# A change to a kernel

A Trainium2 kernel in raw Bass. Each change is traced through the code before it is run; then its result is given, and at the end why.

## The inputs

From the reference program:

~~~python
kernel_name = 'mk_adj_preln_d4_adj_r2_9ab509'
~~~

The reference program's inputs, by name, type and shape:

~~~text
x: float32 [128, 128, 256]
adj: float32 [128, 128, 128]
L0_gnn_W1: float32 [512, 256]
L0_gnn_b1: float32 [512]
L0_gnn_gamma: float32 [512]
L0_gnn_beta: float32 [512]
L0_gnn_W2: float32 [256, 512]
L0_gnn_b2: float32 [256]
L1_gnn_W: float32 [256, 256]
L1_gnn_b: float32 [256]
L2_gnn_w: float32 [256, 256]
L2_gnn_a: float32 [256]
L3_gnn_W1: float32 [256, 256]
L3_gnn_b1: float32 [256]
L3_gnn_W2: float32 [256, 256]
L3_gnn_b2: float32 [256]
L3_gnn_W3: float32 [256, 256]
L3_gnn_b3: float32 [256]
~~~

## The kernel

This version passes the check below.

~~~python
from contextlib import ExitStack
import concourse.bass as bass
from concourse import mybir
from concourse.alu_op_type import AluOpType as ALU
F32 = mybir.dt.float32
F32R = mybir.dt.float32r
ACT = mybir.ActivationFunctionType
P = 128
J = 2
STREAMS = ("A", "B", "C", "D")
LN_EPS = 1e-5
TINY = 1.1754944e-38
LEAK = 0.1
PERIOD = 88.0
PE_SLOTS = {
    "G": 5.35, "0U": 12.31, "0W": 15.06, "1U": 28.24, "1W": 29.30, "2U": 37.53, "2W": 47.58, "3S": 58.05,
    "3U": 67.04, "3W": 71.77, "4U": 79.22, "4W": 81.45, "5U": 88.19, "5W": 92.43, "6U": 94.56, "6W": 97.75}
ACT_SLOTS = {
    "B": 7.76, "G": 9.11, "H0": 19.41, "0U": 20.10, "SH": 27.67, "0W": 29.48, "0Z": 35.13, "1U": 38.55,
    "1W": 50.06, "2U": 50.52, "2W": 52.65, "2X": 62.96, "3T": 66.43, "R": 66.74, "3E": 70.56, "3U": 74.63,
    "3W": 85.75, "4U": 88.17, "4W": 94.08, "5U": 95.60, "5W": 104.13, "6U": 105.95}
DVE_SLOTS = {
    "T": 1.35, "X": 1.84, "TC": 2.52, "TB": 3.72, "XA": 3.92, "DA": 7.12, "DB": 7.63, "DC": 8.09, "DD": 16.85,
    "0U": 19.97, "0W": 24.84, "0S": 27.11, "0A": 27.54, "1U": 32.14, "1W": 36.20, "1S": 38.08, "1A": 40.42,
    "2U": 47.94, "2W": 50.48, "2S": 51.69, "2A": 52.99, "2N": 56.85, "2H": 56.91, "2L": 59.70, "3L": 66.92,
    "3R": 68.47, "3E": 68.78, "3U": 72.60, "3I": 73.27, "3J": 74.81, "3W": 75.32, "3S": 75.46, "3A": 78.04,
    "4U": 88.72, "5U": 93.48, "6U": 100.06, "6W": 107.35}
POOL_SLOTS = {
    "N0": 23.21, "DI": 32.53, "RX": 35.58, "RB": 43.38, "NZ": 46.54, "RH": 50.72, "AT": 51.59, "N1": 53.29,
    "2A": 68.84, "N2": 70.77, "2S": 75.24, "N3": 94.85, "X3": 99.95}
SP_SLOTS = {
    "F": -62.50, "W": -31.17, "X": -29.19, "D": -22.11, "R": -19.11, "T": 2.34, "O": 88.50}
def ordered(slots):
    entries = []
    for i, s in enumerate(STREAMS):
        for step, at in slots.items():
            at += i * PERIOD / len(STREAMS)
            entries.append((at % PERIOD, s, step, -int(at // PERIOD)))
    return [x[1:] for x in sorted(entries)]
PE_ORDER, ACT_ORDER, DVE_ORDER, POOL_ORDER, SP_ORDER = map(ordered, (PE_SLOTS, ACT_SLOTS, DVE_SLOTS, POOL_SLOTS, SP_SLOTS))
def program(nc, xs, adj_t, adj_r, w1t, w2t, l1w, l2w, l2wt, l3w1, l3w2, l3w3, cols, b1, b2, l1b, l3b1, l3b2, l3b3, out):
    GROUPS = xs.shape[0]
    D = l1w.shape[2]
    DC = D // P
    DH = w1t.shape[2]
    HC = DH // P
    with ExitStack() as ctx:
        def sb(name, shape, dt=F32):
            return ctx.enter_context(nc.sbuf_tensor(name, shape, dt))
        sems = {}
        PER_STREAM = ("x_loaded", "tf_loaded", "t_loaded", "r_loaded", "first_row_loaded", "diagonal_loaded", "stored")
        def sem(name, s=""):
            key = f"{name}_{s}" if name in PER_STREAM else name
            if key not in sems:
                sems[key] = ctx.enter_context(nc.semaphore(key))
            return sems[key]
        WIDTH = {"0W": (DC, DH), "1W": (HC, D), "2W": (DC, D), "3W": (DC, D), "4W": (DC, D), "5W": (DC, D), "6W": (DC, D)}
        W_STEPS = tuple(WIDTH)
        U_STEPS = tuple(f"{i}U" for i in range(7))
        WHI = {step: sb(f"WHI{step}", [P, *shape], F32R) for step, shape in WIDTH.items()}
        WLO = {step: sb(f"WLO{step}", [P, *shape], F32R) for step, shape in WIDTH.items()}
        COLS = sb("COLS", [P, 2 * HC + DC])
        GAMMA, BETA, ACOL = COLS[:, 0:HC], COLS[:, HC:2 * HC], COLS[:, 2 * HC:]
        B1 = sb("B1", [P, DH])
        B2, L1B, L3B1, L3B2, L3B3 = (sb(n, [P, D]) for n in ("B2", "L1B", "L3B1", "L3B2", "L3B3"))
        BIAS = {step: sb(f"BIAS{step}", [P, J, D], F32R) for step in ("4W", "5W")}
        SHARES = sb("SHARES", [P, P], F32R)
        BW = sb("BW", [P, D])
        WA = sb("WA", [P, D])
        SPREAD = sb("SPREAD", [P, HC + DC, P])
        IDENT = sb("IDENT", [P, P])
        IDENTR = sb("IDENTR", [P, P], F32R)
        OFFDIAG = sb("OFFDIAG", [P, P])
        ONES = sb("ONES", [P, P])
        JUNK = sb("JUNK", [P, J, P])
        MONE, MHALF, EIGHTH, EPS = (sb(n, [P, J]) for n in ("MONE", "MHALF", "EIGHTH", "EPS"))
        def per_stream(name, *shape, dt=F32):
            return {s: sb(f"{name}_{s}", [P, *shape], dt) for s in STREAMS}
        X = per_stream("X", J, D)
        T = per_stream("T", J, P)
        TF = per_stream("TF", J, P)
        R = per_stream("R", J, P)
        BHT = per_stream("BHT", J, P + 2)
        DIAG = per_stream("DIAG", J)
        HT = per_stream("HT", J, P)
        AT = per_stream("AT", J, P)
        G = per_stream("G", J, P + 2)
        GZ = per_stream("GZ", J, P)
        H = per_stream("H", J, D)
        H0 = per_stream("H0", J, D)
        UHI = per_stream("UHI", J * DH, dt=F32R)
        ULO = per_stream("ULO", J * DH, dt=F32R)
        Z = per_stream("Z", J, DH)
        RES = per_stream("RES", J, D)
        TMP = per_stream("TMP", J, D)
        AE = per_stream("AE", J, P)
        O = per_stream("O", J, D)
        BN = per_stream("BN", J, 6)
        MV = per_stream("MV", J, 2)
        LN = per_stream("LN", 4, J)
        VE, NMU, RSTD, NB = range(4)
        ST = per_stream("ST", 13, J)
        CNT, CNM, BE, DNM, DNI, DN, S2, DG1, DINV, SC, S8, RSR, RSA = range(13)
        RR = per_stream("RR", J)
        SHI = per_stream("SHI", J, dt=F32R)
        SLO = per_stream("SLO", J, dt=F32R)
        DNS, DGH = ({s: G[s][:, :, P + i] for s in STREAMS} for i in range(2))
        WIDE = [ctx.enter_context(nc.psum_tensor(f"WIDE{n}", [P, J, 512], F32)) for n in range(2)]
        BANK = [ctx.enter_context(nc.psum_tensor(f"BANK{n}", [P, 512], F32)) for n in range(4)]
        WIDE_STEPS = ("0W", "1U")
        WIDE_TURNS = [x for x in PE_ORDER if x[1] in WIDE_STEPS]
        BANK_TURNS = [x for x in PE_ORDER if x[1] not in WIDE_STEPS]
        def bank(s, step):
            turns, banks = (WIDE_TURNS, WIDE) if step in WIDE_STEPS else (BANK_TURNS, BANK)
            return banks[[x[:2] for x in turns].index((s, step)) % len(banks)]
        SETUP = WIDE[1 - [x[:2] for x in WIDE_TURNS].index(("A", "0W")) % 2]
        W1, W2, W2G = sb("W1", [P, DC, DH]), sb("W2", [P, HC, D]), sb("W2G", [P, HC, D])
        L2WT = TMP["D"]
        RAW = {"0W": W1, "1W": W2, "2W": O["A"], "3W": O["B"], "4W": O["C"], "5W": O["D"], "6W": RES["D"]}
        block = ctx.enter_context(nc.Block())
        def pair(a):
            return a.unsqueeze(1).to_broadcast([P, J, a.shape[-1]])
        def done_at(s, k):
            return len(STREAMS) * k + STREAMS.index(s) + 1
        LIVE = [(s, back) for s in STREAMS for back in (0, -1)]
        def run(eng, order, parts, setup={}, per_pass=(1,)):
            def values(k):
                return {(s, back): dict(dma=16 * (k + back + 1), v=[J * done_at(s, k + back) - J + j + 1 for j in range(J)],
                                        **{f"n{m}": m * done_at(s, k + back) for m in per_pass}) for s, back in LIVE}
            for s, step, back in order:
                if not back:
                    parts[step](s, values(0)[s, 0], 0)
                    if (s, step) in setup:
                        setup[s, step]()
            with eng.Fori(1, GROUPS) as k:
                loop = {(s, back): {f"n{m}": eng.snap(len(STREAMS) * m * k + m * done_at(s, back)) for m in per_pass}
                        for s, back in LIVE}
                dma = {back: eng.snap(16 * k + 16 * (back + 1)) for back in (0, -1)}
                for s, back in LIVE:
                    loop[s, back]["dma"] = dma[back]
                    loop[s, back]["v"] = [eng.snap(len(STREAMS) * J * k + J * done_at(s, back) - J + j + 1) for j in range(J)]
                for s, step, back in order:
                    parts[step](s, loop[s, back], loop)
            for s, step, back in order:
                if back:
                    parts[step](s, values(GROUPS)[s, back], GROUPS)
        @block.sync
        def _(sp):
            def load_x(s, group, n):
                if n is not None:
                    sp.wait_ge(sem("rest_x"), n)
                sp.dma_start(X[s][:, :, :], xs[group, STREAMS.index(s)]).then_inc(sem("x_loaded", s), 16)
            def load_front(s, group, n):
                if n is not None:
                    sp.wait_ge(sem("ht_ready"), n)
                sp.dma_start(TF[s][:, :, :], adj_t[group, STREAMS.index(s)]).then_inc(sem("tf_loaded", s), 16)
            def load_first_row(s, group, n):
                if n is not None:
                    sp.wait_ge(sem("pG"), n)
                sp.dma_start(BHT[s][:, :, P:P + 1], adj_t[group, STREAMS.index(s), :, :, 0:1], allow_slow_non_contiguous=True)\
                    .then_inc(sem("first_row_loaded", s), 16)
            def load_diagonal(s, group, n):
                if n is not None:
                    sp.wait_ge(sem("deg_ready"), n)
                rows = adj_r[group, STREAMS.index(s)]
                diagonal = bass.AP(rows.tensor, rows.offset, [[J * P + 1, P], [P, J], [1, 1]])
                sp.dma_start(DIAG[s][:, :].unsqueeze(2), diagonal, allow_slow_non_contiguous=True)\
                    .then_inc(sem("diagonal_loaded", s), 16)
            def load_r(s, group, n):
                if n is not None:
                    sp.wait_ge(sem("rr_ready"), n)
                sp.dma_start(R[s][:, :, :], adj_r[group, STREAMS.index(s)]).then_inc(sem("r_loaded", s), 16)
            def load_t(s, group, n):
                if n is not None:
                    sp.wait_ge(sem("p6U"), n)
                sp.dma_start(T[s][:, :, :], adj_t[group, STREAMS.index(s)]).then_inc(sem("t_loaded", s), 16)
            def load(s):
                for part in (load_front, load_x, load_first_row, load_diagonal):
                    part(s, 0, None)
            def load_rest(s):
                for part in (load_r, load_t):
                    part(s, 0, None)
            def store(s, group, n):
                sp.wait_ge(sem("c6W"), n)
                sp.dma_start(out[group, STREAMS.index(s)], O[s][:, :, :]).then_inc(sem("stored", s), 16)
            load("A")
            sp.dma_start(W1[:, :, :], w1t).then_inc(sem("w1_loaded"), 16)
            sp.dma_start(COLS[:, :], cols).then_inc(sem("cols_loaded"), 16)
            sp.dma_start(W2[:, :, :], w2t).then_inc(sem("w2_loaded"), 16)
            sp.dma_start(L2WT[:, :, :], l2wt).then_inc(sem("w2_loaded"), 16)
            for dst, src in ((B1, b1), (B2, b2), (L1B, l1b), (L3B1, l3b1), (L3B2, l3b2), (L3B3, l3b3)):
                sp.dma_start(dst[:, :], src.partition_broadcast(P)).then_inc(sem("bias_loaded"), 16)
            load_rest("A")
            load("B")
            for step, src in (("2W", l1w), ("3W", l2w), ("4W", l3w1), ("5W", l3w2), ("6W", l3w3)):
                sp.dma_start(RAW[step][:, :, :], src).then_inc(sem("weights_loaded"), 16)
            load_rest("B")
            for s in STREAMS[2:]:
                load(s)
                load_rest(s)
            parts = {"X": load_x, "F": load_front, "W": load_first_row, "D": load_diagonal, "R": load_r, "T": load_t, "O": store}
            def one_pass(k):
                for s, step, back in SP_ORDER:
                    if isinstance(k, int) and not (0 if step == "O" else 1) <= k + back < GROUPS:
                        continue
                    before = back if step == "O" else back - 1
                    n = len(STREAMS) * k + done_at(s, before)
                    if isinstance(k, int):
                        parts[step](s, k + back, n)
                    else:
                        parts[step](s, k + back, sp.snap(n))
            one_pass(0)
            with sp.Fori(1, GROUPS - 1) as k:
                one_pass(k)
            one_pass(GROUPS - 1)
            one_pass(GROUPS)
            for s in STREAMS:
                sp.wait_ge(sem("stored", s), 16 * (GROUPS + 1))
        @block.tensor
        def _(pe):
            def shifts():
                pe.wait_ge(sem("spread_ready"), 1)
                pe.wait_ge(sem("w2_loaded"), 32)
                for m in range(HC):
                    nc.tensor.matmul(SETUP[:, 0, 0:D], SPREAD[:, m, :], W2[:, m, :], start=(m == 0), stop=(m == HC - 1))
                for m in range(DC):
                    nc.tensor.matmul(SETUP[:, 0, D:2 * D], SPREAD[:, HC + m, :], L2WT[:, m, :], start=(m == 0),
                                     stop=(m == DC - 1))
                pe.wait_ge(sem("w2g_ready"), 1)
                for m in range(HC):
                    last = nc.tensor.matmul(SETUP[:, 1, 0:D], ONES[:, :], W2G[:, m, :], start=(m == 0), stop=(m == HC - 1))
                last.then_inc(sem("shift_products"), 1)
            FREED = {"G": "cG", "3S": "sums_done", **{step: f"l{step}" for step in U_STEPS}, **{step: f"c{step}" for step in W_STEPS}}
            FREED_BY = {"c0W": J, "l1U": J, "c1W": J, "c2W": J, "c3W": J}
            def bank_free(s, step, k):
                turns, banks = (WIDE_TURNS, WIDE) if step in WIDE_STEPS else (BANK_TURNS, BANK)
                n = [x[:2] for x in turns].index((s, step))
                same = [(turns[m], 0) for m in range(n - len(banks), -1, -len(banks))]
                same += [(turns[m], 1) for m in range(len(turns) - 1, -1, -1) if (n - m) % len(banks) == 0]
                for (s0, step0, back0), before in same:
                    signal = FREED[step0]
                    times = FREED_BY.get(signal, 1)
                    if isinstance(k, dict):
                        live = k[s0, back0 - before]
                        value = live["n1"] if times == 1 else live["v"][J - 1]
                    else:
                        group = k - before + back0
                        if not 0 <= group < GROUPS:
                            continue
                        value = times * done_at(s0, group)
                    pe.wait_ge(sem(signal), value)
                    return
            def incidences(s, c, k):
                pe.wait_ge(sem("first_row_loaded", s), c["dma"])
                pe.wait_ge(sem("bht_ready"), c["n1"])
                bank_free(s, "G", k)
                for j in range(J):
                    last = nc.tensor.matmul(bank(s, "G")[:, j * (P + 2):(j + 1) * (P + 2)], HT[s][:, j, :], BHT[s][:, j, :],
                                            start=True, stop=True)
                last.then_inc(sem("pG"), 1)
            def unit(step, lhs, rhs, *signals, rows=None):
                def f(s, c, k):
                    for name in signals:
                        pe.wait_ge(sem(name), c["n1"])
                    for j in range(J):
                        if rows is not None:
                            pe.wait_ge(sem(rows), c["v"][j])
                        if j == 0:
                            bank_free(s, step, k)
                        for m in range(DC):
                            at = j * D + m * P
                            last = nc.tensor.matmul(bank(s, step)[:, at:at + P], lhs[s][:, j, m * P:(m + 1) * P], rhs(s, j),
                                                    start=True, stop=True)
                    last.then_inc(sem(f"p{step}"), 1)
                return f
            def unit_hidden(s, c, k):
                for j in range(J):
                    pe.wait_ge(sem("gz_ready"), c["v"][j])
                    if j == 0:
                        bank_free(s, "1U", k)
                    for m in range(HC):
                        last = nc.tensor.matmul(bank(s, "1U")[:, j, m * P:(m + 1) * P], Z[s][:, j, m * P:(m + 1) * P],
                                                GZ[s][:, j, :], start=True, stop=True)
                    last.then_inc(sem("p1U"), 1)
            def weigh(step):
                chunks, n = WIDTH[step]
                hi, lo = WHI[step], WLO[step]
                def f(s, c, k):
                    if k == 0:
                        pe.wait_ge(sem("weights_split"), W_STEPS.index(step) + 1)
                    pe.wait_ge(sem(f"c{step[0]}U"), c["v"][0] if step == "1W" else c["n1"])
                    bank_free(s, step, k)
                    to = bank(s, step)
                    biased = step in BIAS
                    if biased:
                        nc.tensor.matmul(to[:, :], SHARES[:, :], BIAS[step][:, :, :], start=True, stop=False)
                    for j in range(J):
                        dst = to[:, j, :] if step == "0W" else to[:, j * n:(j + 1) * n]
                        at = [j * chunks * P + m * P for m in range(chunks)]
                        if step == "1W" and j:
                            pe.wait_ge(sem("c1U"), c["v"][j])
                        for w in (lo, hi):
                            for m in range(chunks):
                                nc.tensor.matmul(dst, UHI[s][:, at[m]:at[m] + P], w[:, m, :],
                                                 start=(w is lo and m == 0 and not biased), stop=False)
                        if step == "1W":
                            pe.wait_ge(sem("l1U"), c["v"][j])
                        elif j == 0:
                            pe.wait_ge(sem(f"l{step[0]}U"), c["n1"])
                        for m in range(chunks):
                            last = nc.tensor.matmul(dst, ULO[s][:, at[m]:at[m] + P], hi[:, m, :], start=False,
                                                    stop=(m == chunks - 1 and (j == J - 1 or not biased)))
                        if step == "0W" or j == J - 1:
                            last.then_inc(sem(f"p{step}"), 1)
                return f
            def spread_scores(s, c, k):
                pe.wait_ge(sem("scores_split"), c["n1"])
                bank_free(s, "3S", k)
                for j in range(J):
                    for part in (SHI, SLO):
                        last = nc.tensor.matmul(bank(s, "3S")[:, j * P:(j + 1) * P], part[s][:, j:j + 1].to_broadcast([P, P]),
                                                IDENTR[:, :], start=(part is SHI), stop=(part is SLO))
                last.then_inc(sem("p3S"), 1)
            parts = {
                "G": incidences, "1U": unit_hidden, "3S": spread_scores,
                "0U": unit("0U", H0, lambda s, j: G[s][:, j, 0:P], "cG", rows="h0_ready"),
                "2U": unit("2U", H, lambda s, j: AT[s][:, j, :], "at_ready", rows="h1_ready"),
                "3U": unit("3U", H, lambda s, j: AE[s][:, j, :], "ae_ready"),
                "4U": unit("4U", H, lambda s, j: T[s][:, j, :], rows="h3_ready"),
                "5U": unit("5U", H, lambda s, j: T[s][:, j, :], "c4W"),
                "6U": unit("6U", H, lambda s, j: T[s][:, j, :], "c5W"),
                **{step: weigh(step) for step in W_STEPS}}
            run(pe, PE_ORDER, parts, {("A", "0U"): shifts, ("A", "0W"): lambda: pe.wait_ge(sem("shifts_ready"), 1)})
        @block.scalar
        def _(act):
            def high(step, name, value):
                act.wait_ge(sem(name), value)
                nc.scalar.activation(WHI[step][:, :, :], RAW[step][:, :, :], ACT.Copy).then_inc(sem("weights_high"), 1)
            def high_rest():
                for step in W_STEPS[2:]:
                    high(step, "weights_loaded", 5 * 16)
            def normalise(src, dst, ready, done):
                def f(s, c, k):
                    act.wait_ge(sem(ready), c["n1"])
                    for j in range(J):
                        nc.scalar.activation(dst[s][:, j, :], src[s][:, j, :], ACT.Relu, bias=LN[s][:, NB, j:j + 1],
                                             scale=LN[s][:, RSTD, j:j + 1]).then_inc(sem(done), 1)
                return f
            def row_sums(s, c, k):
                act.wait_ge(sem("r_loaded", s), c["dma"])
                for j in range(J):
                    last = nc.scalar.activation(JUNK[:, j, :], R[s][:, j, :], ACT.Copy, accum_out=ST[s][:, RSR, j:j + 1])
                last.then_inc(sem("rsr_ready"), 1)
            def by_members(s, c, k):
                act.wait_ge(sem("be_ready"), c["n1"])
                for j in range(J):
                    last = nc.scalar.activation(BHT[s][:, j, 0:P], HT[s][:, j, :], ACT.Copy, scale=ST[s][:, BE, j:j + 1])
                last.then_inc(sem("bht_ready"), 1)
            def take_g(s, c, k):
                act.wait_ge(sem("pG"), c["n1"])
                nc.scalar.activation(G[s][:, :, :], bank(s, "G")[:, 0:J * (P + 2)], ACT.Copy).then_inc(sem("cG"), 1)
            def shift(s, c, k):
                if k == 0:
                    act.wait_ge(sem("shifts_ready"), 1)
                act.wait_ge(sem("s2_ready"), c["n1"])
                for j in range(J):
                    last = nc.scalar.activation(TMP[s][:, j, :], BW[:, :], ACT.Copy, scale=ST[s][:, S2, j:j + 1])
                last.then_inc(sem("shift_ready"), 1)
            def take(step):
                def f(s, c, k):
                    act.wait_ge(sem(f"p{step}"), c["n1"])
                    nc.scalar.activation(UHI[s][:, 0:J * D], bank(s, step)[:, :], ACT.Copy).then_inc(sem(f"c{step}"), 1)
                return f
            def take_hidden(s, c, k):
                for j in range(J):
                    act.wait_ge(sem("p1U"), c["v"][j])
                    nc.scalar.activation(UHI[s][:, j * DH:(j + 1) * DH], bank(s, "1U")[:, j, :], ACT.Copy).then_inc(sem("c1U"), 1)
            def hidden_relu(s, c, k):
                for j in range(J):
                    act.wait_ge(sem("c0W"), c["v"][j])
                    nc.scalar.activation(Z[s][:, j, :], Z[s][:, j, :], ACT.Relu).then_inc(sem("hidden_ready"), 1)
            def scale_g(s, c, k):
                act.wait_ge(sem("lnz_ready"), c["n1"])
                for j in range(J):
                    nc.scalar.activation(GZ[s][:, j, :], G[s][:, j, 0:P], ACT.Copy, scale=LN[s][:, RSTD, j:j + 1])\
                        .then_inc(sem("gz_ready"), 1)
            def gcn_tanh(s, c, k):
                for j in range(J):
                    act.wait_ge(sem("c2W"), c["v"][j])
                    nc.scalar.activation(TMP[s][:, j, :], TMP[s][:, j, :], ACT.Tanh).then_inc(sem("tanh_ready"), 1)
            def scores_tanh(s, c, k):
                act.wait_ge(sem("s8_ready"), c["n1"])
                act.wait_ge(sem("p3S"), c["n1"])
                for j in range(J):
                    last = nc.scalar.activation(AE[s][:, j, :], bank(s, "3S")[:, j * P:(j + 1) * P], ACT.Tanh,
                                                bias=ST[s][:, S8, j:j + 1], scale=0.125)
                last.then_inc(sem("scores_tanh"), 1)
            def scores_exp(s, c, k):
                act.wait_ge(sem("scores_leak"), c["n1"])
                to = bank(s, "3S")[:, 0:J * P]
                nc.scalar.activation(to, to, ACT.Exp, scale=8.0).then_inc(sem("e_ready"), 1)
            def relu(step):
                def f(s, c, k):
                    act.wait_ge(sem(f"p{step}"), c["n1"])
                    nc.scalar.activation(H[s][:, :, :], bank(s, step)[:, :], ACT.Relu).then_inc(sem(f"c{step}"), 1)
                return f
            parts = {"R": row_sums, "H0": normalise(X, H0, "ln0_ready", "h0_ready"), "B": by_members, "G": take_g, "SH": shift,
                     "0U": take("0U"), "0W": hidden_relu, "0Z": scale_g, "1U": take_hidden,
                     "1W": normalise(RES, H, "ln1_ready", "h1_ready"), "2U": take("2U"), "2W": gcn_tanh,
                     "2X": normalise(RES, H, "ln2_ready", "h2_ready"), "3T": scores_tanh, "3E": scores_exp,
                     "3U": take("3U"), "3W": normalise(RES, H, "ln3_ready", "h3_ready"), "4U": take("4U"), "4W": relu("4W"),
                     "5U": take("5U"), "5W": relu("5W"), "6U": take("6U")}
            high("0W", "w1_loaded", 16)
            run(act, ACT_ORDER, parts, {("A", "0U"): lambda: high("1W", "w2c_ready", 1), ("A", "0W"): high_rest})
        @block.vector
        def _(dve):
            def low_weights(step):
                dve.wait_ge(sem("weights_high"), W_STEPS.index(step) + 1)
                nc.vector.tensor_tensor(WLO[step][:, :, :], RAW[step][:, :, :], WHI[step][:, :, :].bitcast(F32),
                                        ALU.subtract).then_inc(sem("weights_split"), 1)
            def first_weights():
                dve.wait_ge(sem("cols_loaded"), 16)
                for m in range(HC):
                    nc.vector.tensor_scalar(SPREAD[:, m, :], ONES[:, :], BETA[:, m:m + 1], None, ALU.mult)
                for m in range(DC):
                    last = nc.vector.tensor_scalar(SPREAD[:, HC + m, :], ONES[:, :], ACOL[:, m:m + 1], None, ALU.mult)
                last.then_inc(sem("spread_ready"), 1)
                dve.wait_ge(sem("ident_ready"), 1)
                nc.vector.tensor_copy(IDENTR[:, :], IDENT[:, :])
                dve.wait_ge(sem("w2_loaded"), 32)
                for m in range(HC):
                    last = nc.vector.tensor_scalar(W2G[:, m, :], W2[:, m, :], GAMMA[:, m:m + 1], None, ALU.mult)
                last.then_inc(sem("w2g_ready"), 1)
                low_weights("0W")
            def centred_weights():
                dve.wait_ge(sem("shift_products"), 1)
                nc.vector.tensor_copy(BW[:, :], SETUP[:, 0, 0:D])
                nc.vector.tensor_copy(WA[:, :], SETUP[:, 0, D:2 * D])
                for m in range(HC):
                    last = nc.vector.scalar_tensor_tensor(W2[:, m, :], SETUP[:, 1, 0:D], -1.0 / DH, W2G[:, m, :], ALU.mult, ALU.add)
                last.then_inc(sem("w2c_ready"), 1)
                nc.vector.tensor_scalar(SHARES[:, :], ONES[:, :], 2 / P, None, ALU.mult).then_inc(sem("shifts_ready"), 1)
            def last_weights():
                low_weights("1W")
                dve.wait_ge(sem("bias_loaded"), 6 * 16)
                for step, row in (("4W", L3B1), ("5W", L3B2)):
                    for j in range(J):
                        last = nc.vector.tensor_copy(BIAS[step][:, j, :], row[:, :])
                last.then_inc(sem("bias_high"), 1)
                dve.wait_ge(sem("bias_high"), 1)
                for step, row in (("4W", L3B1), ("5W", L3B2)):
                    for j in range(J):
                        rest = BIAS[step][P // 2:P, j, :]
                        nc.vector.tensor_tensor(rest, row[P // 2:P, :], rest.bitcast(F32), ALU.subtract)
                for step in W_STEPS[2:]:
                    low_weights(step)
            def stats(src, tag, ready=None):
                def f(s, c, k):
                    if ready is None:
                        dve.wait_ge(sem("x_loaded", s), c["dma"])
                    for j in range(J):
                        if ready is not None:
                            dve.wait_ge(sem(ready), c["v"][j])
                        last = nc.vector.bn_stats(BN[s][:, j, :], src[s][:, j, :])
                    last.then_inc(sem("bn" + tag), 1)
                return f
            def aggregate(tag):
                def f(s, c, k):
                    dve.wait_ge(sem("bn" + tag), c["n1"])
                    for j in range(J):
                        nc.vector.bn_aggr(MV[s][:, j, :], BN[s][:, j, :]).then_inc(sem("mv" + tag), 2)
                return f
            def members(s, c, k):
                dve.wait_ge(sem("tf_loaded", s), c["dma"])
                for j in range(J):
                    last = nc.vector.tensor_scalar(HT[s][:, j, :], TF[s][:, j, :], 0.0, 0.0, ALU.not_equal, ALU.add,
                                                   accum_out=ST[s][:, CNT, j:j + 1])
                last.then_inc(sem("ht_ready"), 1)
            def members_some(s, c, k):
                dve.wait_ge(sem("ht_ready"), c["n1"])
                nc.vector.tensor_scalar(ST[s][:, CNM, :], ST[s][:, CNT, :], 1.0, None, ALU.max).then_inc(sem("cnm"), 1)
            def members_share(s, c, k):
                dve.wait_ge(sem("cnm"), c["n1"])
                nc.vector.reciprocal(ST[s][:, BE, :], ST[s][:, CNM, :]).then_inc(sem("be_ready"), 1)
            def degrees(s, c, k):
                dve.wait_ge(sem("diagonal_loaded", s), c["dma"])
                dve.wait_ge(sem("cG"), c["n1"])
                nc.vector.tensor_scalar(ST[s][:, DNM, :], DNS[s], TINY, None, ALU.max).then_inc(sem("dnm"), 1)
                nc.vector.scalar_tensor_tensor(ST[s][:, DG1, :], DIAG[s][:, :], 0.0, DGH[s], ALU.is_equal, ALU.add)\
                    .then_inc(sem("deg_ready"), 1)
            def degrees_inverse(s, c, k):
                dve.wait_ge(sem("dnm"), c["n1"])
                nc.vector.reciprocal(ST[s][:, DNI, :], ST[s][:, DNM, :]).then_inc(sem("dni"), 1)
            def degrees_positive(s, c, k):
                dve.wait_ge(sem("dni"), c["n1"])
                nc.vector.scalar_tensor_tensor(ST[s][:, DN, :], DNS[s], 0.0, ST[s][:, DNI, :], ALU.is_gt, ALU.mult)\
                    .then_inc(sem("dn_ready"), 1)
            def shift_scale(s, c, k):
                dve.wait_ge(sem("dn_ready"), c["n1"])
                nc.vector.tensor_tensor(ST[s][:, S2, :], ST[s][:, DN, :], DGH[s], ALU.mult).then_inc(sem("s2_ready"), 1)
            def low(step):
                def f(s, c, k):
                    dve.wait_ge(sem(f"c{step}"), c["n1"])
                    nc.vector.tensor_tensor(ULO[s][:, 0:J * D], bank(s, step)[:, :], UHI[s][:, 0:J * D].bitcast(F32),
                                            ALU.subtract).then_inc(sem(f"l{step}"), 1)
                return f
            def low_hidden(s, c, k):
                for j in range(J):
                    dve.wait_ge(sem("c1U"), c["v"][j])
                    half = slice(j * DH, (j + 1) * DH)
                    nc.vector.tensor_tensor(ULO[s][:, half], bank(s, "1U")[:, j, :], UHI[s][:, half].bitcast(F32),
                                            ALU.subtract).then_inc(sem("l1U"), 1)
            def hidden(s, c, k):
                if k == 0:
                    dve.wait_ge(sem("bias_loaded"), 6 * 16)
                for j in range(J):
                    dve.wait_ge(sem("p0W"), c["v"][j])
                    nc.vector.scalar_tensor_tensor(Z[s][:, j, :], bank(s, "0W")[:, j, :], ST[s][:, DN, j:j + 1], B1[:, :],
                                                   ALU.mult, ALU.add).then_inc(sem("c0W"), 1)
            def conv_out(s, c, k):
                dve.wait_ge(sem("rest_ready"), c["n1"])
                dve.wait_ge(sem("p1W"), c["n1"])
                for j in range(J):
                    nc.vector.scalar_tensor_tensor(RES[s][:, j, :], bank(s, "1W")[:, j * D:(j + 1) * D],
                                                   ST[s][:, DN, j:j + 1], RES[s][:, j, :], ALU.mult, ALU.add)\
                        .then_inc(sem("c1W"), 1)
            def gcn_out(s, c, k):
                dve.wait_ge(sem("dinv"), c["n1"])
                dve.wait_ge(sem("p2W"), c["n1"])
                for j in range(J):
                    nc.vector.scalar_tensor_tensor(TMP[s][:, j, :], bank(s, "2W")[:, j * D:(j + 1) * D],
                                                   ST[s][:, DINV, j:j + 1], L1B[:, :], ALU.mult, ALU.add)\
                        .then_inc(sem("c2W"), 1)
            def node_scores(s, c, k):
                if k == 0:
                    dve.wait_ge(sem("shifts_ready"), 1)
                for j in range(J):
                    dve.wait_ge(sem("h2_ready"), c["v"][j])
                    last = nc.vector.scalar_tensor_tensor(Z[s][:, j, 0:D], H[s][:, j, :], 1.0, WA[:, :], ALU.mult, ALU.mult,
                                                          accum_out=ST[s][:, SC, j:j + 1])
                last.then_inc(sem("s_ready"), 1)
            def scores_high(s, c, k):
                dve.wait_ge(sem("s_ready"), c["n1"])
                nc.vector.tensor_copy(SHI[s][:, :], ST[s][:, SC, :]).then_inc(sem("s_high"), 1)
            def scores_low(s, c, k):
                dve.wait_ge(sem("s_high"), c["n1"])
                nc.vector.tensor_tensor(SLO[s][:, :], ST[s][:, SC, :], SHI[s][:, :].bitcast(F32), ALU.subtract)\
                    .then_inc(sem("scores_split"), 1)
            def leak(s, c, k):
                dve.wait_ge(sem("scores_tanh"), c["n1"])
                nc.vector.scalar_tensor_tensor(bank(s, "3S")[:, 0:J * P], AE[s][:, :, :], LEAK, AE[s][:, :, :], ALU.mult,
                                               ALU.max).then_inc(sem("scores_leak"), 1)
            def attend(s, c, k):
                dve.wait_ge(sem("t_loaded", s), c["dma"])
                dve.wait_ge(sem("e_ready"), c["n1"])
                nc.vector.tensor_tensor(AE[s][:, :, :], bank(s, "3S")[:, 0:J * P], T[s][:, :, :],
                                        ALU.mult).then_inc(sem("ae_ready"), 1)
            def attention_sums(s, c, k):
                dve.wait_ge(sem("e_ready"), c["n1"])
                for j in range(J):
                    last = nc.vector.scalar_tensor_tensor(Z[s][:, j, 0:P], bank(s, "3S")[:, j * P:(j + 1) * P], 1.0,
                                                          R[s][:, j, :], ALU.mult, ALU.mult, accum_out=ST[s][:, RSA, j:j + 1])
                last.then_inc(sem("sums_done"), 1)
            def sums_inverse(s, c, k):
                dve.wait_ge(sem("sums_done"), c["n1"])
                nc.vector.reciprocal(ST[s][:, RSA, :], ST[s][:, RSA, :]).then_inc(sem("rsa_inverse"), 1)
            def sums_ratio(s, c, k):
                dve.wait_ge(sem("rsr_ready"), c["n1"])
                dve.wait_ge(sem("rsa_inverse"), c["n1"])
                nc.vector.tensor_tensor(RR[s][:, :], ST[s][:, RSA, :], ST[s][:, RSR, :], ALU.mult).then_inc(sem("rr_ready"), 1)
            def attention_out(s, c, k):
                dve.wait_ge(sem("rr_ready"), c["n1"])
                dve.wait_ge(sem("p3W"), c["n1"])
                for j in range(J):
                    nc.vector.scalar_tensor_tensor(RES[s][:, j, :], bank(s, "3W")[:, j * D:(j + 1) * D],
                                                   RR[s][:, j:j + 1], RES[s][:, j, :], ALU.mult, ALU.add)\
                        .then_inc(sem("c3W"), 1)
            def last_out(s, c, k):
                dve.wait_ge(sem("stored", s), c["dma"])
                dve.wait_ge(sem("x3b_ready"), c["n1"])
                dve.wait_ge(sem("p6W"), c["n1"])
                nc.vector.tensor_tensor(O[s][:, :, :], bank(s, "6W")[:, :], RES[s][:, :, :], ALU.add).then_inc(sem("c6W"), 1)
            parts = {"X": stats(X, "0"), "XA": aggregate("0"), "T": members, "TC": members_some, "TB": members_share,
                     "DA": degrees, "DB": degrees_inverse, "DC": degrees_positive, "DD": shift_scale, "0W": hidden,
                     "0S": stats(Z, "z", "hidden_ready"), "0A": aggregate("z"), "1W": conv_out, "1S": stats(RES, "1", "c1W"),
                     "1A": aggregate("1"), "2W": gcn_out, "2S": stats(RES, "2", "x2_ready"), "2A": aggregate("2"),
                     "2N": node_scores, "2H": scores_high, "2L": scores_low, "3L": leak, "3E": attend, "3R": attention_sums,
                     "3I": sums_inverse, "3J": sums_ratio, "3W": attention_out, "3S": stats(RES, "3", "c3W"),
                     "3A": aggregate("3"), "6W": last_out, **{step: low(step) for step in U_STEPS}, "1U": low_hidden}
            dve.wait_ge(sem("ones_ready"), 1)
            run(dve, DVE_ORDER, parts, {("A", "TB"): first_weights, ("A", "0U"): centred_weights, ("A", "0S"): last_weights})
        @block.gpsimd
        def _(pool):
            for s in STREAMS:
                nc.gpsimd.memset(BHT[s][:, :, P + 1], 1.0)
            nc.gpsimd.memset(ONES[:, :], 1.0).then_inc(sem("ones_ready"), 1)
            nc.gpsimd.memset(EIGHTH[:, :], 0.125)
            nc.gpsimd.memset(EPS[:, :], LN_EPS)
            for s in STREAMS:
                nc.gpsimd.memset(LN[s][:, :, :], 0.0).then_inc(sem("stored", s), 16)
            nc.gpsimd.memset(MONE[:, :], -1.0)
            nc.gpsimd.memset(MHALF[:, :], -0.5).then_inc(sem("mhalf_ready"), 1)
            nc.gpsimd.memset(IDENT[:, :], 0.0).then_inc(sem("zeros_ready"), 1)
            pool.wait_ge(sem("zeros_ready"), 1)
            nc.gpsimd.affine_select(out=IDENT[:, :], in_=IDENT[:, :], compare_op=ALU.not_equal, fill=1.0, base=0,
                                    pattern=[[-1, P]], channel_multiplier=1).then_inc(sem("ident_ready"), 1)
            pool.wait_ge(sem("ident_ready"), 1)
            nc.gpsimd.tensor_tensor(OFFDIAG[:, :], ONES[:, :], IDENT[:, :], ALU.subtract).then_inc(sem("offdiag_ready"), 1)
            pool.wait_ge(sem("mhalf_ready"), 1)
            pool.wait_ge(sem("offdiag_ready"), 1)
            def norm(tag, scale=None):
                def f(s, c, k):
                    ve, nmu, rstd, nb = (LN[s][:, i, :] for i in (VE, NMU, RSTD, NB))
                    if scale is not None:
                        pool.wait_ge(sem("dinv"), c["n1"])
                    pool.wait_ge(sem("mv" + tag), c["n4"])
                    nc.gpsimd.tensor_tensor(ve, MV[s][:, :, 1], EPS[:, :], ALU.add).then_inc(sem("ve" + tag), 1)
                    if tag != "z":
                        nc.gpsimd.tensor_tensor(nmu, MV[s][:, :, 0], MONE[:, :], ALU.mult)
                    pool.wait_ge(sem("ve" + tag), c["n1"])
                    nc.gpsimd.tensor_tensor(rstd, ve, MHALF[:, :], ALU.pow)\
                        .then_inc(sem("lnz_ready" if tag == "z" else "rstd" + tag), 1)
                    if tag == "z":
                        return
                    pool.wait_ge(sem("rstd" + tag), c["n1"])
                    if scale is not None:
                        nc.gpsimd.tensor_tensor(rstd, rstd, ST[s][:, scale, :], ALU.mult).then_inc(sem("rstd_scaled"), 1)
                        pool.wait_ge(sem("rstd_scaled"), c["n1"])
                    nc.gpsimd.tensor_tensor(nb, nmu, rstd, ALU.mult).then_inc(sem(f"ln{tag}_ready"), 1)
                return f
            def with_loops(s, c, k):
                pool.wait_ge(sem("ht_ready"), c["n1"])
                nc.gpsimd.tensor_tensor(AT[s][:, :, :], HT[s][:, :, :], pair(OFFDIAG[:, :]), ALU.mult)\
                    .then_inc(sem("at_offdiag"), 1)
                pool.wait_ge(sem("at_offdiag"), c["n1"])
                nc.gpsimd.tensor_tensor(AT[s][:, :, :], AT[s][:, :, :], pair(IDENT[:, :]), ALU.add).then_inc(sem("at_ready"), 1)
            def gcn_degrees(s, c, k):
                pool.wait_ge(sem("deg_ready"), c["n1"])
                nc.gpsimd.tensor_tensor(ST[s][:, DINV, :], ST[s][:, DG1, :], MHALF[:, :], ALU.pow).then_inc(sem("dinv"), 1)
            def rest_x(s, c, k):
                pool.wait_ge(sem("x_loaded", s), c["dma"])
                pool.wait_ge(sem("stored", s), c["dma"])
                pool.wait_ge(sem("shift_ready"), c["n1"])
                nc.gpsimd.tensor_tensor(RES[s][:, :, :], TMP[s][:, :, :], X[s][:, :, :], ALU.add).then_inc(sem("rest_x"), 1)
            def rest_b2(s, c, k):
                if k == 0:
                    pool.wait_ge(sem("bias_loaded"), 6 * 16)
                pool.wait_ge(sem("rest_x"), c["n1"])
                nc.gpsimd.tensor_tensor(RES[s][:, :, :], RES[s][:, :, :], pair(B2[:, :]), ALU.add).then_inc(sem("rest_b2"), 1)
            def rest_h(s, c, k):
                pool.wait_ge(sem("h0_ready"), c["v"][J - 1])
                pool.wait_ge(sem("rest_b2"), c["n1"])
                nc.gpsimd.tensor_tensor(RES[s][:, :, :], RES[s][:, :, :], H0[s][:, :, :], ALU.add).then_inc(sem("rest_ready"), 1)
            def gcn_add(s, c, k):
                for j in range(J):
                    pool.wait_ge(sem("tanh_ready"), c["v"][j])
                    nc.gpsimd.tensor_tensor(RES[s][:, j, :], RES[s][:, j, :], TMP[s][:, j, :], ALU.add)\
                        .then_inc(sem("x2_ready"), 1)
            def node_scores(s, c, k):
                pool.wait_ge(sem("s_ready"), c["n1"])
                nc.gpsimd.tensor_tensor(ST[s][:, S8, :], ST[s][:, SC, :], EIGHTH[:, :], ALU.mult).then_inc(sem("s8_ready"), 1)
            def last_bias(s, c, k):
                pool.wait_ge(sem("h3_ready"), c["v"][J - 1])
                nc.gpsimd.tensor_tensor(RES[s][:, :, :], RES[s][:, :, :], pair(L3B3[:, :]), ALU.add).then_inc(sem("x3b_ready"), 1)
            parts = {"N0": norm("0"), "AT": with_loops, "DI": gcn_degrees, "RX": rest_x, "RB": rest_b2, "RH": rest_h,
                     "NZ": norm("z"), "N1": norm("1", DINV), "2A": gcn_add, "N2": norm("2"), "2S": node_scores, "N3": norm("3"),
                     "X3": last_bias}
            run(pool, POOL_ORDER, parts, per_pass=(1, 4))
def kernel(x, adj, L0_gnn_W1, L0_gnn_b1, L0_gnn_gamma, L0_gnn_beta, L0_gnn_W2, L0_gnn_b2, L1_gnn_W, L1_gnn_b,
           L2_gnn_w, L2_gnn_a, L3_gnn_W1, L3_gnn_b1, L3_gnn_W2, L3_gnn_b2, L3_gnn_W3, L3_gnn_b3):
    import numpy as np
    import concourse.bacc as bacc
    from concourse.bass_utils import run_bass_kernel_spmd as launch
    x, adj = np.asarray(x), np.asarray(adj)
    n, c, d = x.shape
    g = n // (len(STREAMS) * J)
    def grouped(a):
        return a.reshape(g, len(STREAMS), J, a.shape[1], a.shape[2]).transpose(0, 1, 3, 2, 4)
    def chunked(w):
        w = np.asarray(w)
        return w.reshape(-1, P, w.shape[1]).transpose(1, 0, 2)
    def column(v):
        return np.asarray(v).reshape(-1, P).T
    arrays = {
        "xs": grouped(x), "adj_t": grouped(adj.transpose(0, 2, 1)), "adj_r": grouped(adj),
        "w1t": chunked(np.asarray(L0_gnn_W1).T), "w2t": chunked(np.asarray(L0_gnn_W2).T), "l1w": chunked(L1_gnn_W),
        "l2w": chunked(L2_gnn_w), "l2wt": chunked(np.asarray(L2_gnn_w).T), "l3w1": chunked(L3_gnn_W1),
        "l3w2": chunked(L3_gnn_W2), "l3w3": chunked(L3_gnn_W3),
        "cols": np.concatenate([column(L0_gnn_gamma), column(L0_gnn_beta), column(L2_gnn_a)], axis=1),
        "b1": L0_gnn_b1, "b2": L0_gnn_b2, "l1b": L1_gnn_b, "l3b1": L3_gnn_b1, "l3b2": L3_gnn_b2, "l3b3": L3_gnn_b3}
    arrays = {k: np.ascontiguousarray(np.asarray(a)) for k, a in arrays.items()}
    nc = bacc.Bacc("TRN2", target_bir_lowering=False, num_devices=1)
    args = {k: nc.dram_tensor(f"in_{k}", a.shape, mybir.dt.from_np(a.dtype), kind="ExternalInput").ap()
            for k, a in arrays.items()}
    out = nc.dram_tensor("out_rows", arrays["xs"].shape, F32, kind="ExternalOutput").ap()
    program(nc, **args, out=out)
    r = launch(nc, [{f"in_{k}": a for k, a in arrays.items()}], core_ids=[0])
    rows = r.results[0]["out_rows"]
    return rows.transpose(0, 1, 3, 2, 4).reshape(n, c, d)
~~~

## The check

Each version is built for the chip and then run in the instruction-level simulator with its race detector on. The run must end, and the outputs must be finite and agree with the reference within bounds. A version can fail by a data race, a semaphore race, a deadlock, NaN or inf, wrong values, a read of memory that it has not written, or a refusal by the build. The simulator fills memory that was never written with NaN and refuses most reads of bytes that still belong to an earlier tile.

## Change 1, to the kernel above

~~~diff
--- before.py
+++ after.py
@@ -20,13 +20,13 @@
     "1W": 50.06, "2U": 50.52, "2W": 52.65, "2X": 62.96, "3T": 66.43, "R": 66.74, "3E": 70.56, "3U": 74.63,
     "3W": 85.75, "4U": 88.17, "4W": 94.08, "5U": 95.60, "5W": 104.13, "6U": 105.95}
 DVE_SLOTS = {
-    "T": 1.35, "X": 1.84, "TC": 2.52, "TB": 3.72, "XA": 3.92, "DA": 7.12, "DB": 7.63, "DC": 8.09, "DD": 16.85,
+    "T": 1.35, "X": 1.84, "XA": 3.92, "DA": 7.12, "DC": 16.50, "DD": 16.85,
     "0U": 19.97, "0W": 24.84, "0S": 27.11, "0A": 27.54, "1U": 32.14, "1W": 36.20, "1S": 38.08, "1A": 40.42,
     "2U": 47.94, "2W": 50.48, "2S": 51.69, "2A": 52.99, "2N": 56.85, "2H": 56.91, "2L": 59.70, "3L": 66.92,
     "3R": 68.47, "3E": 68.78, "3U": 72.60, "3I": 73.27, "3J": 74.81, "3W": 75.32, "3S": 75.46, "3A": 78.04,
     "4U": 88.72, "5U": 93.48, "6U": 100.06, "6W": 107.35}
 POOL_SLOTS = {
-    "N0": 23.21, "DI": 32.53, "RX": 35.58, "RB": 43.38, "NZ": 46.54, "RH": 50.72, "AT": 51.59, "N1": 53.29,
+    "TB": 22.80, "N0": 23.21, "DB": 29.00, "DI": 32.53, "RX": 35.58, "RB": 43.38, "NZ": 46.54, "RH": 50.72, "AT": 51.59, "N1": 53.29,
     "2A": 68.84, "N2": 70.77, "2S": 75.24, "N3": 94.85, "X3": 99.95}
 SP_SLOTS = {
     "F": -62.50, "W": -31.17, "X": -29.19, "D": -22.11, "R": -19.11, "T": 2.34, "O": 88.50}
@@ -476,21 +476,11 @@
                     last = nc.vector.tensor_scalar(HT[s][:, j, :], TF[s][:, j, :], 0.0, 0.0, ALU.not_equal, ALU.add,
                                                    accum_out=ST[s][:, CNT, j:j + 1])
                 last.then_inc(sem("ht_ready"), 1)
-            def members_some(s, c, k):
-                dve.wait_ge(sem("ht_ready"), c["n1"])
-                nc.vector.tensor_scalar(ST[s][:, CNM, :], ST[s][:, CNT, :], 1.0, None, ALU.max).then_inc(sem("cnm"), 1)
-            def members_share(s, c, k):
-                dve.wait_ge(sem("cnm"), c["n1"])
-                nc.vector.reciprocal(ST[s][:, BE, :], ST[s][:, CNM, :]).then_inc(sem("be_ready"), 1)
             def degrees(s, c, k):
                 dve.wait_ge(sem("diagonal_loaded", s), c["dma"])
                 dve.wait_ge(sem("cG"), c["n1"])
-                nc.vector.tensor_scalar(ST[s][:, DNM, :], DNS[s], TINY, None, ALU.max).then_inc(sem("dnm"), 1)
                 nc.vector.scalar_tensor_tensor(ST[s][:, DG1, :], DIAG[s][:, :], 0.0, DGH[s], ALU.is_equal, ALU.add)\
                     .then_inc(sem("deg_ready"), 1)
-            def degrees_inverse(s, c, k):
-                dve.wait_ge(sem("dnm"), c["n1"])
-                nc.vector.reciprocal(ST[s][:, DNI, :], ST[s][:, DNM, :]).then_inc(sem("dni"), 1)
             def degrees_positive(s, c, k):
                 dve.wait_ge(sem("dni"), c["n1"])
                 nc.vector.scalar_tensor_tensor(ST[s][:, DN, :], DNS[s], 0.0, ST[s][:, DNI, :], ALU.is_gt, ALU.mult)\
@@ -580,15 +570,15 @@
                 dve.wait_ge(sem("x3b_ready"), c["n1"])
                 dve.wait_ge(sem("p6W"), c["n1"])
                 nc.vector.tensor_tensor(O[s][:, :, :], bank(s, "6W")[:, :], RES[s][:, :, :], ALU.add).then_inc(sem("c6W"), 1)
-            parts = {"X": stats(X, "0"), "XA": aggregate("0"), "T": members, "TC": members_some, "TB": members_share,
-                     "DA": degrees, "DB": degrees_inverse, "DC": degrees_positive, "DD": shift_scale, "0W": hidden,
+            parts = {"X": stats(X, "0"), "XA": aggregate("0"), "T": members,
+                     "DA": degrees, "DC": degrees_positive, "DD": shift_scale, "0W": hidden,
                      "0S": stats(Z, "z", "hidden_ready"), "0A": aggregate("z"), "1W": conv_out, "1S": stats(RES, "1", "c1W"),
                      "1A": aggregate("1"), "2W": gcn_out, "2S": stats(RES, "2", "x2_ready"), "2A": aggregate("2"),
                      "2N": node_scores, "2H": scores_high, "2L": scores_low, "3L": leak, "3E": attend, "3R": attention_sums,
                      "3I": sums_inverse, "3J": sums_ratio, "3W": attention_out, "3S": stats(RES, "3", "c3W"),
                      "3A": aggregate("3"), "6W": last_out, **{step: low(step) for step in U_STEPS}, "1U": low_hidden}
             dve.wait_ge(sem("ones_ready"), 1)
-            run(dve, DVE_ORDER, parts, {("A", "TB"): first_weights, ("A", "0U"): centred_weights, ("A", "0S"): last_weights})
+            run(dve, DVE_ORDER, parts, {("A", "XA"): first_weights, ("A", "0U"): centred_weights, ("A", "0S"): last_weights})
         @block.gpsimd
         def _(pool):
             for s in STREAMS:
@@ -634,6 +624,13 @@
                     .then_inc(sem("at_offdiag"), 1)
                 pool.wait_ge(sem("at_offdiag"), c["n1"])
                 nc.gpsimd.tensor_tensor(AT[s][:, :, :], AT[s][:, :, :], pair(IDENT[:, :]), ALU.add).then_inc(sem("at_ready"), 1)
+            def members_share(s, c, k):
+                pool.wait_ge(sem("ht_ready"), c["n1"])
+                nc.gpsimd.tensor_scalar(ST[s][:, BE, :], ST[s][:, CNT, :], 1.0, -1.0, ALU.max, ALU.pow)\
+                    .then_inc(sem("be_ready"), 1)
+            def degrees_inverse(s, c, k):
+                pool.wait_ge(sem("cG"), c["n1"])
+                nc.gpsimd.tensor_scalar(ST[s][:, DNI, :], DNS[s], TINY, -1.0, ALU.max, ALU.pow).then_inc(sem("dni"), 1)
             def gcn_degrees(s, c, k):
                 pool.wait_ge(sem("deg_ready"), c["n1"])
                 nc.gpsimd.tensor_tensor(ST[s][:, DINV, :], ST[s][:, DG1, :], MHALF[:, :], ALU.pow).then_inc(sem("dinv"), 1)
@@ -662,7 +659,7 @@
             def last_bias(s, c, k):
                 pool.wait_ge(sem("h3_ready"), c["v"][J - 1])
                 nc.gpsimd.tensor_tensor(RES[s][:, :, :], RES[s][:, :, :], pair(L3B3[:, :]), ALU.add).then_inc(sem("x3b_ready"), 1)
-            parts = {"N0": norm("0"), "AT": with_loops, "DI": gcn_degrees, "RX": rest_x, "RB": rest_b2, "RH": rest_h,
+            parts = {"N0": norm("0"), "TB": members_share, "DB": degrees_inverse, "AT": with_loops, "DI": gcn_degrees, "RX": rest_x, "RB": rest_b2, "RH": rest_h,
                      "NZ": norm("z"), "N1": norm("1", DINV), "2A": gcn_add, "N2": norm("2"), "2S": node_scores, "N3": norm("3"),
                      "X3": last_bias}
             run(pool, POOL_ORDER, parts, per_pass=(1, 4))
~~~

### Trace

1. The hunks in order.
 - DVE_SLOTS loses "TC", "TB", "DB"; "DC" moves from 8.09 to 16.50.
 - POOL_SLOTS gains "TB" 22.80 and "DB" 29.00.
 - The VectorE functions for CNM, BE and DNI go, and DNM leaves `degrees`; semaphores `cnm` and `dnm` vanish.
 - VectorE `parts` loses the names; `first_weights` is keyed to ("A","XA").
 - GpSimd gains `members_share` (ST CNT to BE, `be_ready`) and `degrees_inverse` (DNS in G to ST DNI, `dni`).
 - GpSimd `parts` gains both.

2. Names and counters. Every key of both slot tables has a part, and "XA" at 3.92 is a step of stream A with back 0, so the setup fires once. `run(pool, ..., per_pass=(1, 4))` supplies `c["n1"]`. TB for A, B, C, D lies at 22.80, 44.80, 66.80 and 88.80, so D becomes 0.80 with back -1. Prologue increments give A=1, B=2, C=3; loop k=1 starts with D of group 0, which makes `be_ready` 4, the value awaited by D's B. DB of D is at 95.00, back -1 likewise. A middle trip k=5 gives A 21, B 22, C 23, after D of group 4 gave 20. The epilogue runs D of the last group. `be_ready` and `dni` each have one incrementing engine in stream order, so no wait can be met by another stream's increment.

3. Operands of the new instructions. `nc.gpsimd.tensor_scalar(ST[s][:, BE, :], ST[s][:, CNT, :], 1.0, -1.0, ALU.max, ALU.pow)` works on [128, 2] fp32 in SBUF. DNS is `G[s][:, :, P]`, a stride of 130 elements, partition in dim 0; G is SBUF, so the Trainium skill's bar on GpSimd touching PSUM is not met. `ALU.pow` already runs on this engine through tensor_tensor. The Trainium skill does not say whether the two-operation scalar form takes pow here; nothing printed refuses it.

4. Values. max(count, 1) to the power -1 is the old reciprocal. For a zero DNS, TINY to the power -1 is about 8.5e37, below the fp32 maximum of 3.4e38, and `is_gt` then multiplies it by 0. The result is finite zero, as intended.

5. Does BE get overwritten while ScalarE still uses it? TB of group k waits `ht_ready` k. Members k is queued on VectorE after DA k-1, which waits `cG` k-1; that follows `pG`, which follows `bht_ready` k-1, incremented by the last ScalarE reader of BE. Closed.

6. Does CNT get overwritten under TB? Members k+1 comes after DA k, hence after `cG` k, `pG` k, `bht_ready` k, and `be_ready` k. The new reader signals at the end of that chain. HT is visible to `by_members` through `be_ready`, whose producer waited `ht_ready`; TB's increment is on the instruction itself.

7. Does DNI or G race? DB k waits `cG` k, so G is written. The last DNI reader, DC k-1, precedes DD k-1 (which waits `dn_ready`) and members k on VectorE; `cG` k depends on members k. For G: the next `take_g` needs `be_ready` k+1, hence members k+1, which is after DC k, and DC k waits `dni` k. DC dropped no wait on `cG`: DA on the same queue still has it, and DC also gets it through `dni`. Both hazards close.

8. Does the late TB slot close a loop? ScalarE B at 7.76 now depends on GpSimd up to 22.80, while VectorE DA at 7.12 follows ScalarE G at 9.11 and TensorE G at 5.35. Everything on GpSimd up to 22.80, shifting other streams by 22:
 - RX 13.58 needs SH at 5.67, which needs DD at -5.15.
 - X3 11.95 needs ScalarE 3W at -2.25.
 - N1 9.29 needs VectorE 1A at -3.58.
 - 2S 9.24 needs 2N at -9.15; N3 6.85 needs 3A at -9.96.
 - DI 10.53, DB 7.00, RB 21.38 and 2A 2.84 need still older work.
 - TB itself needs members at 1.35.
 VectorE before 1.35 includes 3L 0.92 and 4U 0.72, whose ScalarE sources are at 0.43 and 0.17. 3T at 0.43 needs 2S at 9.24, which is before 22.80. No path reaches ScalarE 7.76, TensorE 5.35 or VectorE 7.12.

9. Does DB at 29.00 close one with DC at 16.50? GpSimd up to 29.00 adds:
 - N0 23.21 from XA 3.92; NZ 24.54 from 0A at 5.54.
 - 2A 24.84 from ScalarE 2W at 8.65, fed by VectorE 2W at 6.48; here B at 7.76 needs only GpSimd 22.80.
 - N2 26.77 from VectorE 2A at 8.99.
 - RH 28.72 from H0 at -2.59.
 - N3 28.85 from VectorE 3A at 12.04, which stands behind 1U at 10.14; that needs ScalarE 1U at 16.55, TensorE 1U at 6.24 and 0Z at 13.13, fed by NZ at 24.54.
 The latest VectorE step reached is 12.04, below 16.50. The chain ends without a cycle, with N3 only 0.15 ahead of DB.

10. Startup. `first_weights` now follows XA, which waits only its own `bn0`. Its waits are for loads, `ident_ready` from the GpSimd preamble, and `weights_high` from ScalarE before its run. Weights for 0W are still split before TensorE's first 0W wait.

11. DC's delay. DN is consumed by DD at 16.85, 0W at 24.84 and 1W at 36.20, all still after DC at 16.50; the `dn_ready` wait remains in DD. The VectorE steps that DC has moved past for other streams use their own ST tiles.

12. Weighing. No certain fault appears. The riskiest new access is DB's read of G against the next `take_g`, closed by `dve.wait_ge(sem("dni"), c["n1"])` in DC ahead of the next members. The residual doubt is acceptance of the scalar pow form on GpSimd. The forecast is a pass.

Verdict before the run: it passes the check (chance of passing: 80 in 100).

### Result

The version was refused by the build.

~~~text
AssertionError: tensor_scalar on nc.gpsimd: op0=max and op1=pow must each be one of bypass, add, subtract, mult, max, min, is_equal, is_gt, is_ge, is_le, is_lt, the Pool engine's TENSOR_SCALAR op set (neuron-cc: NCC_IXCG966 "Instruction engine check failed (Pool)"; a bit-vector op pair is a Vector-engine-only form there, NCC_IBIR766). not_equal and the bit-vector ops run on nc.vector.tensor_scalar; divide, pow, mod and abs_max on neither engine's tensor_scalar
  line 582, in program: @block.gpsimd
  line 665, in _: run(pool, POOL_ORDER, parts, per_pass=(1, 4))
  line 132, in run: parts[step](s, values(0)[s, 0], 0)
  line 629, in members_share: nc.gpsimd.tensor_scalar(ST[s][:, BE, :], ST[s][:, CNT, :], 1.0, -1.0, ALU.max, ALU.pow)\
~~~

## Why change 1 failed

Another version passed the same check. Against the failing version:

~~~diff
--- before.py
+++ after.py
@@ -20,13 +20,13 @@
     "1W": 50.06, "2U": 50.52, "2W": 52.65, "2X": 62.96, "3T": 66.43, "R": 66.74, "3E": 70.56, "3U": 74.63,
     "3W": 85.75, "4U": 88.17, "4W": 94.08, "5U": 95.60, "5W": 104.13, "6U": 105.95}
 DVE_SLOTS = {
-    "T": 1.35, "X": 1.84, "XA": 3.92, "DA": 7.12, "DC": 16.50, "DD": 16.85,
+    "T": 1.35, "X": 1.84, "XA": 3.92, "DA": 7.12, "DB": 7.63, "DC": 8.09, "DD": 16.85,
     "0U": 19.97, "0W": 24.84, "0S": 27.11, "0A": 27.54, "1U": 32.14, "1W": 36.20, "1S": 38.08, "1A": 40.42,
     "2U": 47.94, "2W": 50.48, "2S": 51.69, "2A": 52.99, "2N": 56.85, "2H": 56.91, "2L": 59.70, "3L": 66.92,
     "3R": 68.47, "3E": 68.78, "3U": 72.60, "3I": 73.27, "3J": 74.81, "3W": 75.32, "3S": 75.46, "3A": 78.04,
     "4U": 88.72, "5U": 93.48, "6U": 100.06, "6W": 107.35}
 POOL_SLOTS = {
-    "TB": 22.80, "N0": 23.21, "DB": 29.00, "DI": 32.53, "RX": 35.58, "RB": 43.38, "NZ": 46.54, "RH": 50.72, "AT": 51.59, "N1": 53.29,
+    "TB": 22.80, "N0": 23.21, "DI": 32.53, "RX": 35.58, "RB": 43.38, "NZ": 46.54, "RH": 50.72, "AT": 51.59, "N1": 53.29,
     "2A": 68.84, "N2": 70.77, "2S": 75.24, "N3": 94.85, "X3": 99.95}
 SP_SLOTS = {
     "F": -62.50, "W": -31.17, "X": -29.19, "D": -22.11, "R": -19.11, "T": 2.34, "O": 88.50}
@@ -73,7 +73,7 @@
         OFFDIAG = sb("OFFDIAG", [P, P])
         ONES = sb("ONES", [P, P])
         JUNK = sb("JUNK", [P, J, P])
-        MONE, MHALF, EIGHTH, EPS = (sb(n, [P, J]) for n in ("MONE", "MHALF", "EIGHTH", "EPS"))
+        MONE, MHALF, EIGHTH, EPS, LEAST = (sb(n, [P, J]) for n in ("MONE", "MHALF", "EIGHTH", "EPS", "LEAST"))
         def per_stream(name, *shape, dt=F32):
             return {s: sb(f"{name}_{s}", [P, *shape], dt) for s in STREAMS}
         X = per_stream("X", J, D)
@@ -479,8 +479,12 @@
             def degrees(s, c, k):
                 dve.wait_ge(sem("diagonal_loaded", s), c["dma"])
                 dve.wait_ge(sem("cG"), c["n1"])
+                nc.vector.tensor_scalar(ST[s][:, DNM, :], DNS[s], TINY, None, ALU.max).then_inc(sem("dnm"), 1)
                 nc.vector.scalar_tensor_tensor(ST[s][:, DG1, :], DIAG[s][:, :], 0.0, DGH[s], ALU.is_equal, ALU.add)\
                     .then_inc(sem("deg_ready"), 1)
+            def degrees_inverse(s, c, k):
+                dve.wait_ge(sem("dnm"), c["n1"])
+                nc.vector.reciprocal(ST[s][:, DNI, :], ST[s][:, DNM, :]).then_inc(sem("dni"), 1)
             def degrees_positive(s, c, k):
                 dve.wait_ge(sem("dni"), c["n1"])
                 nc.vector.scalar_tensor_tensor(ST[s][:, DN, :], DNS[s], 0.0, ST[s][:, DNI, :], ALU.is_gt, ALU.mult)\
@@ -571,7 +575,7 @@
                 dve.wait_ge(sem("p6W"), c["n1"])
                 nc.vector.tensor_tensor(O[s][:, :, :], bank(s, "6W")[:, :], RES[s][:, :, :], ALU.add).then_inc(sem("c6W"), 1)
             parts = {"X": stats(X, "0"), "XA": aggregate("0"), "T": members,
-                     "DA": degrees, "DC": degrees_positive, "DD": shift_scale, "0W": hidden,
+                     "DA": degrees, "DB": degrees_inverse, "DC": degrees_positive, "DD": shift_scale, "0W": hidden,
                      "0S": stats(Z, "z", "hidden_ready"), "0A": aggregate("z"), "1W": conv_out, "1S": stats(RES, "1", "c1W"),
                      "1A": aggregate("1"), "2W": gcn_out, "2S": stats(RES, "2", "x2_ready"), "2A": aggregate("2"),
                      "2N": node_scores, "2H": scores_high, "2L": scores_low, "3L": leak, "3E": attend, "3R": attention_sums,
@@ -589,6 +593,7 @@
             for s in STREAMS:
                 nc.gpsimd.memset(LN[s][:, :, :], 0.0).then_inc(sem("stored", s), 16)
             nc.gpsimd.memset(MONE[:, :], -1.0)
+            nc.gpsimd.memset(LEAST[:, :], TINY)
             nc.gpsimd.memset(MHALF[:, :], -0.5).then_inc(sem("mhalf_ready"), 1)
             nc.gpsimd.memset(IDENT[:, :], 0.0).then_inc(sem("zeros_ready"), 1)
             pool.wait_ge(sem("zeros_ready"), 1)
@@ -626,11 +631,9 @@
                 nc.gpsimd.tensor_tensor(AT[s][:, :, :], AT[s][:, :, :], pair(IDENT[:, :]), ALU.add).then_inc(sem("at_ready"), 1)
             def members_share(s, c, k):
                 pool.wait_ge(sem("ht_ready"), c["n1"])
-                nc.gpsimd.tensor_scalar(ST[s][:, BE, :], ST[s][:, CNT, :], 1.0, -1.0, ALU.max, ALU.pow)\
-                    .then_inc(sem("be_ready"), 1)
-            def degrees_inverse(s, c, k):
-                pool.wait_ge(sem("cG"), c["n1"])
-                nc.gpsimd.tensor_scalar(ST[s][:, DNI, :], DNS[s], TINY, -1.0, ALU.max, ALU.pow).then_inc(sem("dni"), 1)
+                nc.gpsimd.tensor_tensor(ST[s][:, CNM, :], ST[s][:, CNT, :], LEAST[:, :], ALU.add).then_inc(sem("cnm"), 1)
+                pool.wait_ge(sem("cnm"), c["n1"])
+                nc.gpsimd.tensor_tensor(ST[s][:, BE, :], ST[s][:, CNM, :], MONE[:, :], ALU.pow).then_inc(sem("be_ready"), 1)
             def gcn_degrees(s, c, k):
                 pool.wait_ge(sem("deg_ready"), c["n1"])
                 nc.gpsimd.tensor_tensor(ST[s][:, DINV, :], ST[s][:, DG1, :], MHALF[:, :], ALU.pow).then_inc(sem("dinv"), 1)
@@ -659,7 +662,7 @@
             def last_bias(s, c, k):
                 pool.wait_ge(sem("h3_ready"), c["v"][J - 1])
                 nc.gpsimd.tensor_tensor(RES[s][:, :, :], RES[s][:, :, :], pair(L3B3[:, :]), ALU.add).then_inc(sem("x3b_ready"), 1)
-            parts = {"N0": norm("0"), "TB": members_share, "DB": degrees_inverse, "AT": with_loops, "DI": gcn_degrees, "RX": rest_x, "RB": rest_b2, "RH": rest_h,
+            parts = {"N0": norm("0"), "TB": members_share, "AT": with_loops, "DI": gcn_degrees, "RX": rest_x, "RB": rest_b2, "RH": rest_h,
                      "NZ": norm("z"), "N1": norm("1", DINV), "2A": gcn_add, "N2": norm("2"), "2S": node_scores, "N3": norm("3"),
                      "X3": last_bias}
             run(pool, POOL_ORDER, parts, per_pass=(1, 4))
~~~

The build refuses the first `nc.gpsimd.tensor_scalar(ST[s][:, BE, :], ST[s][:, CNT, :], 1.0, -1.0, ALU.max, ALU.pow)`. The rule comes from the message: each of `op0` and `op1` of a GpSimd `tensor_scalar` must be in a listed set. `max` is in it; `pow` is not, and the message adds that `pow` is on "neither engine's tensor_scalar".

In the prologue of `run`, "TB" of stream A (22.80) is the first GpSimd part with back 0, so `members_share` is met before "DB". `degrees_inverse` uses the same `ALU.max, ALU.pow` pair, so the same rule would refuse it (not run).

The passing kernel computed both reciprocals with `nc.vector.reciprocal` after a `max`. Its `pow` stood only in `nc.gpsimd.tensor_tensor` with the tile `MHALF`.

The repair cures it. `members_share` becomes a `tensor_tensor` add of `LEAST` and a `tensor_tensor` `pow` with `MONE`, ordered by `cnm`; "DB" returns to VectorE with `dnm`. Adding TINY instead of taking the maximum with 1 leaves a count of 1 or more unchanged. An empty column gives BE of about 8.5e37, but its HT entries are all 0, so `by_members` still writes 0.

On a chip. The build refuses this version, so no program exists and nothing reaches a chip.

The trace in hindsight. Step 3 went wrong. It wrote "`ALU.pow` already runs on this engine through tensor_tensor", then "The Trainium skill does not say" and "nothing printed refuses it". It thereby carried a legal operation from one instruction to another and closed on the absence of a rule.

The printed code gave a hint, though no proof. The passing kernel has no `nc.gpsimd.tensor_scalar` at all. It keeps the constants `MONE`, `MHALF`, `EIGHTH` and `EPS` as memset tiles, so that even adding epsilon or raising to -0.5 goes through `tensor_tensor`. Knowledge of the builder's operation set would have settled it. Step 12 named the right doubt but ranked it below an access of G that was already ordered.

Step 8 says "Everything" yet leaves out NZ 2.54, N2 4.77, RH 6.72, AT 7.59 and N0 1.21. It also lists RB 21.38 among the parts that need "still older work", but `rest_b2` waits for `rest_x` of RX at 13.58, earlier in the same GpSimd queue, so this slip is harmless. The passing version still has "TB" at 22.80 and ends, so no deadlock comes from that slot. The trace claimed no second fault.

To carry over. When a change moves arithmetic to GpSimd as `tensor_scalar`, check each of its two operations against that instruction's own set on that engine; a `pow` accepted in `tensor_tensor` does not show that `tensor_scalar` accepts it.
